# A change to a kernel

A Trainium2 kernel in raw Bass. Each change is traced through the code before it is run; then its result is given, and at the end why.

## The inputs

From the reference program:

~~~python
kernel_name = 'mk_xattn_ffn_d1_seqx_r4_b97ab6'
~~~

The reference program's inputs, by name, type and shape:

~~~text
x: float32 [32, 112, 256]
ctx_1024: float32 [32, 375, 256]
mask_1x1xSxS2_ik0: int32 [1, 1, 112, 375]
L0_xattn_Wq: float32 [256, 256]
L0_xattn_bq: float32 [256]
L0_xattn_Wk: float32 [256, 256]
L0_xattn_bk: float32 [256]
L0_xattn_Wv: float32 [256, 256]
L0_xattn_bv: float32 [256]
L0_xattn_Wo: float32 [256, 256]
L0_xattn_bo: float32 [256]
L0_ffn_router_w: float32 [8, 256]
L0_ffn_router_b: float32 [8]
L0_ffn_w1: float32 [8, 1024, 256]
L0_ffn_b1: float32 [8, 1024]
L0_ffn_w2: float32 [8, 256, 1024]
L0_ffn_b2: float32 [8, 256]
L0_ffn_ln_w: float32 [256]
L0_ffn_ln_b: float32 [256]
~~~

## The kernel

This version passes the check below. Parts that the changes do not touch are left out, as marked.

~~~python
from contextlib import ExitStack
import numpy as np
import concourse.bass as bass
from concourse import mybir
F32 = mybir.dt.float32
F16 = mybir.dt.float16
BF16 = mybir.dt.bfloat16
I32 = mybir.dt.int32
U32 = mybir.dt.uint32
ALU = mybir.AluOpType
ACT = mybir.ActivationFunctionType
AX = mybir.AxisListType
P = 128
B, S, T, D = 32, 112, 375, 256
PREPARED = (0, 3, 18, 25, 32)
H, DH = 16, 16
HALVES = D // P
CH = 3
KC = T // CH
PAIRS = H // 2
GROUPS = 4
HG = H // GROUPS
DV = DH + 1
SLOTS = GROUPS * CH
NA, NS = 3, 2
WS = 16.0
SCORE_SCALE = 1.0 / (WS * WS * DH ** 0.5)
MASKED = -float(2 ** 33)
LN1_EPS = 1e-5
E, F = 8, 1024
FC = F // P
WE = 256.0
LN2_EPS = 1e-5
PIECE = E * HALVES * F // B
TS = 256
NT = (2 * B * S + E * (TS - 1)) // TS
NB = NT * TS // P
WIDTHS = (S, E, P, B, NB, NT * E)
def split_steps(eng, step):
    def edge(i):
        step(i, i % 2, i + 1 < B, 0 <= i < B, 1 <= i <= B, 2 <= i <= B + 1, i >= 3, i + 2 < B, i + 3 < B)
    for i in (-1, 0, 1, 2, 3, 4):
        edge(i)
    pairs = (B - 3 - 5) // 2
    with eng.Fori(0, pairs) as j:
        for u in range(2):
            step(j * 2 + (5 + u), 1 - u, True, True, True, True, True, True, True)
    for i in range(5 + 2 * pairs, B + 3):
        edge(i)
def reached(eng, sem, count):
    if not isinstance(count, int) or count > 0:
        eng.wait_ge(sem, count)
def attention_block(nc, sems, ctx, t, keep_all, rows, w2_halves):
    sb = lambda name, shape, dt: ctx.enter_context(nc.sbuf_tensor(name, shape, dt))
    ps = lambda name, shape, dt: ctx.enter_context(nc.psum_tensor(name, shape, dt))
    sem = sems.new
    w2_halves = w2_halves.rearrange("k p b n -> b p k n")
    X, L = keep_all["X"], keep_all["logits"]
    w1h, w1l = (keep_all[n][:].rearrange("p e f d -> p (e f d)").rearrange("p (b n) -> p b n", b=B)
                for n in ("w1h", "w1l"))
    row_tiles = rows[1:1 + B * S, :].rearrange("(b s) n -> b s n", b=B)
    ident = sb("ident", [P, P], F32)
    sel = sb("sel", [KC + 1, P], BF16)
    parity = sb("parity", [P, 2], F32)
# ... lines 65 to 93 left out
    ROW = T + 2 * S
# ... lines 95 to 112 left out
    shift2 = sb("shift2", [S, 1], F32)
    xn2 = sb("xn2", [S, 2, D], F32)
    xt2 = sb("xt2", [P, 2 * HALVES, S], F16)
    rw32 = sb("rw32", [P, HALVES * E], F32)
# ... lines 117 to 122 left out
    def borrow(rows, *shape):
        size = int(np.prod(shape))
        taken[0] += size
        flat = scratch[0:rows, taken[0] - size:taken[0]]
        if len(shape) == 1:
            return flat
        names = "abc"[:len(shape)]
        return flat.rearrange(f"p ({' '.join(names)}) -> p {' '.join(names)}", **dict(zip(names, shape)))
# ... lines 131 to 141 left out
    JOBS = ["xT", "OT", "Q", "K0", "K1", "AT", "V01", "V2", "MT", "WO"]
    bank = {job: pj[n % 2] for n, job in enumerate(JOBS)}
# ... lines 144 to 146 left out
    JOB_AT = {"xT": 0, "OT": 0, "Q": 2, "K0": 3, "K1": 4, "AT": 5, "V01": 6, "V2": 7, "MT": 9, "WO": WO_AT}
# ... lines 148 to 181 left out
    def by_parity(b, u):
        return (b - u) * 8 + 16
    spill = nc.dram_tensor("spill", (2, 3, P, HALVES, ROW), F16, kind="Internal").ap()
    spill_read = [[[spill[u, r].rearrange("(q p) h n -> h p q n", p=32)[k] for k in range(HALVES)]
                   for r in range(3)] for u in range(2)]
    def in_stack(b, u):
        return (b - u) * 24 + 48
    def in_spill(b, u):
        return (b - u) * 48 + 96
    block = ctx.enter_context(nc.Block())
    @block.sync
    def _(sp):
        x_rows = t["x"].rearrange("b s d -> s b d")
        first = PREPARED[1]
        sp.dma_start(w32, t["wqkv"]).then_inc(loaded["w"], 16)
        for dst, src in ((mask_q, t["mask_q"]), (ident[:], t["ident"]), (parity[:], t["parity"]), (bqk[:], t["bqk"])):
            sp.dma_start(dst, src).then_inc(loaded["small"], 16)
        sp.dma_start(X[:, 0:first, :], x_rows[:, 0:first, :]).then_inc(loaded["x0"], 16)
        sp.dma_start(ct[:, 0, :], t["ctxT"][0]).then_inc(ct_in[0], 16)
        for dst, src in ((sel32, t["sel"]), (mask_k, t["mask_k"])):
            sp.dma_start(dst, src).then_inc(loaded["mask_k"], 16)
        sp.dma_start(ct[:, 1, :], t["ctxT"][1]).then_inc(ct_in[1], 16)
        sp.dma_start(X[:, first:B, :], x_rows[:, first:B, :]).then_inc(loaded["x"], 16)
        for dst, src in ((wo[:], t["wo"]), (bv[:], t["bv"]), (bo_row[:], t["bo"]), (rw32[:], t["router_w"]),
                         (rb[:], t["router_b"].to_broadcast([S, E]))):
            sp.dma_start(dst, src).then_inc(loaded["wo"], 16)
        sp.dma_start(keep_all["fixed"][:], t["fixed"]).then_inc(loaded["fixed"], 16)
        def step(i, u, project, find, attend, output, norm, split_next, load_next):
            if load_next:
                reached(sp, ct_hi, i + 2)
                reached(sp, ct_lo, i + 2)
                sp.wait_ge(loaded["x"], 16)
                sp.dma_start(ct[:, 1 - u, :], t["ctxT"][i + 3]).then_inc(ct_in[1 - u], 16)
            if attend:
                sp.wait_ge(loaded["x"], 16)
                sp.wait_ge(w_hi, i)
                sp.wait_ge(w_lo, i)
                sp.dma_start(w2_halves[i - 1], w2_out[:]).then_inc(w_stored, 16)
            if find:
                sp.dma_start(w_in[:], t["w12"][i]).then_inc(w_loaded, 16)
            if project:
                w = 1 - u
                if not isinstance(i, int) or i >= 1:
                    for k in range(HALVES):
                        sp.wait_ge(stacked[k][w], in_stack(i - 1, w))
                sp.wait_ge(q_hi, i + 2)
                for r in (0, 1):
                    sp.dma_start(spill[w, r, :, :, T:ROW], qh[:, w]).then_inc(spilled[w], 16)
                sp.wait_ge(q_lo, i + 2)
                sp.dma_start(spill[w, 2, :, :, T:ROW], ql[:, w]).then_inc(spilled[w], 16)
                for k in range(HALVES):
                    sp.wait_ge(k_hi[k], i + 2)
                for r in (0, 2):
                    sp.dma_start(spill[w, r, :, :, 0:T], kh[:, w]).then_inc(spilled[w], 16)
                if attend:
                    sp.wait_ge(b_scored[SLOTS // 2 - 1], i)
                for k in range(HALVES):
                    sp.wait_ge(k_lo[k], i + 2)
                sp.dma_start(spill[w, 1, :, :, 0:T], kl[:, w]).then_inc(spilled[w], 16)
                sp.wait_ge(spilled[w], in_spill(i + 1, w))
                for k in range(HALVES):
                    if attend and k == 1:
                        sp.wait_ge(b_scored[SLOTS - 1], i)
                    for r in range(3):
                        sp.dma_start(stack[32 * r:32 * r + 32, w, PAIRS // 2 * k:PAIRS // 2 * (k + 1), :],
                                     spill_read[w][r][k]).then_inc(stacked[k][w], 16)
            if norm:
                w = 1 - u
                sp.wait_ge(loaded["x"], 16)
                sp.wait_ge(n_made, i - 2)
                sp.dma_start(row_tiles[i - 3], xn2[:, w, :]).then_inc(n_stored[w], 16)
        sp.wait_ge(filled, 3)
        split_steps(sp, step)
# ... lines 255 to 257 left out
        sp.wait_ge(loaded["fixed"], 16)
    @block.gpsimd
    def _(pool):
        nc.gpsimd.memset(ones, 1.0).then_inc(filled, 1)
        nc.gpsimd.memset(minus_half[:], -0.5).then_inc(filled, 1)
        nc.gpsimd.memset(vt[:], 1.0).then_inc(filled, 1)
        def root1(k):
            lo, hi = PREPARED[k], PREPARED[k + 1]
            pool.wait_ge(varied1, k + 1)
            nc.gpsimd.tensor_tensor(rstd1[:, lo:hi, 0], ve1[:, lo:hi, 0], minus_half[:].to_broadcast([S, hi - lo]),
                                    ALU.pow).then_inc(rooted1, 1)
        pool.wait_ge(filled, 3)
        root1(0)
        pool.wait_ge(ready, 1)
        def split_context(b, u):
            pool.wait_ge(ct_hi, b + 1)
            if not isinstance(b, int) or b >= 2:
                pool.wait_ge(done["V2"], b - 1)
            nc.gpsimd.tensor_tensor(ctl[:, u, :, :].rearrange("p a t -> p (a t)"), ct[:, u, :],
                                    cth[:, u, :, :].rearrange("p a t -> p (a t)"), ALU.subtract).then_inc(ct_lo, 1)
        split_context(0, 0)
        def step(i, u, project, find, attend, output, norm, split_next, load_next):
            if project:
                w = 1 - u
                pool.wait_ge(q_biased, i + 2)
                reached(pool, q_lo, i + 1)
                f, fn, g = "p a r s -> p (a r s)", "p a n -> p (a n)", "p a r s -> p (a r) s"
                keep4 = keep[:].unsqueeze(1).to_broadcast([P, 4, S])
                nc.gpsimd.tensor_tensor(qm[:].rearrange(g), qf[:].rearrange(g), keep4,
                                        ALU.mult).then_inc(q_kept, 1)
                if not isinstance(i, int) or i >= 1:
                    pool.wait_ge(spilled[w], in_spill(i - 1, w))
                nc.gpsimd.tensor_tensor(qh[:, w].rearrange("p a (r s) -> p (a r) s", r=2), qf[:].rearrange(g), keep4,
                                        ALU.mult).then_inc(q_hi, 1)
                pool.wait_ge(q_kept, i + 2)
                pool.wait_ge(q_hi, i + 2)
                nc.gpsimd.tensor_tensor(ql[:, w].rearrange(fn), qm[:].rearrange(f), qh[:, w].rearrange(fn),
                                        ALU.subtract).then_inc(q_lo, 1)
            if norm:
                pool.wait_ge(varied, i - 2)
                nc.gpsimd.tensor_tensor(first_root[:], ve[:], minus_half[:], ALU.pow).then_inc(rooted, 1)
            if output:
                if isinstance(i, int) and i == 2:
                    pool.wait_ge(bo_set, 1)
                nc.gpsimd.tensor_tensor(X[:, i - 2, :], X[:, i - 2, :], bo_all[:], ALU.add).then_inc(xb_out, 1)
            if isinstance(i, int) and i == -1:
                split_context(1, 1)
            if split_next:
                if not isinstance(i, int) or i >= 0:
                    split_context(i + 2, u)
            if isinstance(i, int) and i + 2 < len(PREPARED) - 1:
                root1(i + 2)
        split_steps(pool, step)
    @block.scalar
    def _(act):
        act.wait_ge(ready, 1)
        def split_context(b, u):
            act.wait_ge(ct_in[u], (b // 2 + 1) * 16 if isinstance(b, int) else (b - u) * 8 + 16)
            if not isinstance(b, int) or b >= 2:
                act.wait_ge(done["V2"], b - 1)
            nc.scalar.copy(cth[:, u, :, :].rearrange("p a t -> p (a t)"), ct[:, u, :]).then_inc(ct_hi, 1)
# ... lines 319 to 400 left out
        split_steps(act, step)
    @block.vector
    def _(dve):
        count = [0]
        def tick(instruction):
            count[0] += 1
            instruction.then_inc(prep, 1)
            dve.wait_ge(prep, count[0])
        V = nc.vector
# ... lines 410 to 421 left out
        dve.wait_ge(filled, 3)
        V.tensor_scalar(keep_diag, ident[0:S, 0:S], keep_q[:], None, ALU.mult).then_inc(diag, 1)
        def x_stats(k):
            lo, hi = PREPARED[k], PREPARED[k + 1]
            dve.wait_ge(loaded["x0" if k == 0 else "x"], 16)
            for b in range(lo, hi):
                last = V.bn_stats(stats1[:, b, :], X[:, b, :])
            tick(last)
            for b in range(lo, hi):
                last = V.bn_aggr(mv1[:, b, :], stats1[:, b, :])
            tick(last)
            V.tensor_scalar(ve1[:, lo:hi, 0], mv1[:, lo:hi, 1], LN1_EPS, None, ALU.add).then_inc(varied1, 1)
        def x_scales(k):
            here = slice(PREPARED[k], PREPARED[k + 1])
            r, s, v = rstd1[:, here, 0], shift1[:, here, 0], ve1[:, here, 0]
            dve.wait_ge(rooted1, k + 1)
            tick(V.tensor_tensor(s, r, r, ALU.mult))
            tick(V.tensor_tensor(s, s, v, ALU.mult))
            tick(V.tensor_scalar(s, s, -0.5, 1.5, ALU.mult, ALU.add))
            tick(V.tensor_tensor(r, r, s, ALU.mult))
            tick(V.scalar_tensor_tensor(s, mv1[:, here, 0], -1.0, r, ALU.mult, ALU.mult))
# ... lines 443 to 446 left out
        def normalise(b, u):
            if not isinstance(b, int) or b >= 1:
                dve.wait_ge(done["xT"], b)
            V.tensor_scalar(xn[:], X[:, b, :], rstd1[:, b, :], shift1[:, b, :],
                            ALU.mult, ALU.add).then_inc(xn_made, 1)
        normalise(0, 0)
        V.memset(ot[:], 0.0).then_inc(ready, 1)
        def step(i, u, project, find, attend, output, norm, split_next, load_next):
# ... lines 455 to 463 left out
            for n in range(SLOTS):
# ... lines 465 to 494 left out
                if n == 8 and norm:
# ... lines 496 to 506 left out
                    if not isinstance(i, int) or i >= 5:
                        dve.wait_ge(n_stored[w], by_parity(i - 5, w))
                        dve.wait_ge(done["X2"], i - 4)
                    V.tensor_scalar(xn2[:, w, :], X[:, i - 3, :], rstd2[:], shift2[:], ALU.mult, ALU.add).then_inc(n_made, 1)
                if n == 9 and find:
                    dve.wait_ge(w_hi, i + 1)
# ... lines 513 to 553 left out
        dve.wait_ge(lg_out, B)
    @block.tensor
    def _(pe):
        MM = nc.tensor.matmul
        pe.wait_ge(diag, 1)
        pe.wait_ge(filled, 3)
        MM(pj[0][:, 0:S], ones, keep_diag, start=True, stop=True).then_inc(turned_prep, 1)
        def output_bias():
            pe.wait_ge(loaded["wo"], 16 * 5)
            MM(sbk[1][0:S, 0:D], ones[0:1, 0:S], bo_row[:], start=True, stop=False)
            for a in range(HALVES):
                last = MM(sbk[1][0:S, 0:D], bv[:, a:a + 1].to_broadcast([P, S]), wo[:, a, :], start=False,
                          stop=(a == HALVES - 1))
            last.then_inc(turned_prep, 1)
        pe.wait_ge(ready, 1)
        def project3(out, lhs, rhs):
            for a in range(HALVES):
                (lh, ll), (rh, rl) = lhs(a), rhs(a)
                MM(out, lh, rh, start=(a == 0), stop=False)
                MM(out, lh, rl, start=False, stop=False)
                last = MM(out, ll, rh, start=False, stop=(a == HALVES - 1))
            return last
        def step(i, u, project, find, attend, output, norm, split_next, load_next):
            w = 1 - u
            later = not isinstance(i, int)
            def bank_free(job):
# ... lines 580 to 591 left out
                if n % 2 == 0:
                    reached(pe, top_out, i if later else min(i, B))
                    if not later and i == 0:
                        pe.wait_ge(k_hi[1], 1)
                        pe.wait_ge(k_lo[1], 1)
                else:
                    reached(pe, x2_out, i - 2 if later else min(i - 2, B))
                    reached(pe, v_out[1], i if later else min(i, B))
                    if not later and i == 0:
                        pe.wait_ge(k_hi[0], 1)
                        pe.wait_ge(k_lo[0], 1)
            def find_max(h):
                if h % (H // 2) == 0:
                    pe.wait_ge(stacked[2 * h // H][u], in_stack(i, u))
                if h >= NA:
                    pe.wait_ge(a_top[h - NA], i + 1)
                elif later or i >= 1:
                    pe.wait_ge(a_top[max(g for g in range(H) if g % NA == h)], i)
                    if h < 2:
                        reached(pe, xt2_lo if h == 0 else lg_out, i - 3 if h == 0 else i - 4)
                q = (h % 2) * S
                MM(sa[h % NA][0:S, 0:T], stack[:, u, h // 2, T + q:T + q + S], stack[:, u, h // 2, 0:T],
                   start=True, stop=True).then_inc(a_scored[h], 1)
            def attend_scores(n):
                g, c = divmod(n, CH)
# ... lines 617 to 620 left out
                if n == 0:
                    pe.wait_ge(top_in, 16 * i)
                MM(sbk[n % NS][:, 0:HG * S].rearrange("p (h s) -> p h s", h=HG), sel[:], mb[:, w, g * HG:(g + 1) * HG, c, :],
                   start=True, stop=False)
                for q in range(2):
                    last = MM(sbk[n % NS][:, 2 * S * q:2 * S * (q + 1)], stack[:, w, 2 * g + q, KC * c:KC * c + P],
                              stack[:, w, 2 * g + q, T:ROW], start=False, stop=(q == 1))
                last.then_inc(b_scored[n], 1)
            def attend_values(n):
                g, c = divmod(n, CH)
                pe.wait_ge(b_exp[n], i)
                if n == 0:
                    pe.wait_ge(v_out[1], i)
                    reached(pe, ot_out, i - 1)
                for j in range(HG):
                    last = MM(ot[32 * j:32 * j + DV, g * S:(g + 1) * S], vt[:, w, c, HG * g + j, :],
                              pt[0:KC, n % 4, j * S:(j + 1) * S], start=(c == 0), stop=(c == CH - 1),
                              tile_position=(0, 32 * j))
                last.then_inc(b_pv[n], 1)
            def job(name):
                out = bank[name]
                if name == "xT" and project:
                    pe.wait_ge(xn_made, i + 2)
                    bank_free(name)
                    for a in range(HALVES):
                        last = nc.tensor.transpose(out[:, a * S:(a + 1) * S], xn[:, a * P:(a + 1) * P],
                                                   ident[0:S, 0:S])
                elif name == "OT" and output:
                    pe.wait_ge(ot_out, i - 1)
                    bank_free(name)
                    for g in range(GROUPS):
                        last = nc.tensor.transpose(out[0:S, g * P:(g + 1) * P], ots[:, g * S:(g + 1) * S], ident[:])
                elif name == "Q" and project:
                    pe.wait_ge(xt_lo, i + 2)
# ... lines 655 to 667 left out
                elif name == "AT" and output:
# ... lines 669 to 671 left out
                    for a in range(HALVES):
                        last = nc.tensor.transpose(out[:, a * S:(a + 1) * S], flat[:, a * P:(a + 1) * P],
                                                   ident[0:S, 0:S])
                elif name in ("V01", "V2") and find:
                    bank_free(name)
# ... lines 677 to 680 left out
                elif name == "MT" and find:
                    pe.wait_ge(a_top[H - 1], i + 1)
                    bank_free(name)
                    last = nc.tensor.transpose(out[0:H, 0:S], top[:, u, :], ident[0:S, 0:S])
                elif name == "WO" and output:
                    pe.wait_ge(att_out, i - 1)
                    bank_free(name)
                    for a in range(HALVES):
                        last = MM(out[0:S, 0:D], att[:, a, :], wo[:, a, :], start=(a == 0), stop=(a == HALVES - 1))
                else:
                    return
# ... lines 692 to 697 left out
            for n in range(SLOTS + 2):
# ... lines 699 to 713 left out
                if n == X2_AT and norm:
# ... lines 715 to 718 left out
                    for a in range(HALVES):
                        last = nc.tensor.transpose(turned2[:, a * S:(a + 1) * S], xn2[:, w, a * P:(a + 1) * P],
                                                   ident[0:S, 0:S])
                    last.then_inc(done["X2"], 1)
            if not later and i == 0:
                output_bias()
        def logits(b):
            pe.wait_ge(xt2_hi, b + 1)
            pe.wait_ge(xt2_lo, b + 1)
            reached(pe, lg_out, b)
            project3(logits_out, lambda a: (xt2[:, a, :], xt2[:, HALVES + a, :]),
                     lambda a: (rw[:, 0, a * E:(a + 1) * E], rw[:, 1, a * E:(a + 1) * E])).then_inc(done["LG"], 1)
# ... lines 731 to 733 left out
def route_block(nc, sems, ctx, t, keep, rows, w2_halves):
    sb = lambda name, shape, dt: ctx.enter_context(nc.sbuf_tensor(name, shape, dt))
    ps = lambda name, shape, dt: ctx.enter_context(nc.psum_tensor(name, shape, dt))
    sem = sems.new
    L, cw, tile_expert, take, put = (keep[k] for k in ("logits", "cw", "tile_expert", "take", "put"))
    fixed = keep["fixed"]
    before32, falling, counting, value, spare, tile_start = (
# ... lines 741 to 743 left out
    before = sb("before", [S, S], BF16)
# ... lines 745 to 747 left out
    m = [sb(f"m{k}", [S, B, 1], F32) for k in range(2)]
    first = sb("first", [S, B, 1], F32)
    both = sb("both", [S, B, E], BF16)
    count = [sb(f"count{k}", [S, B, E], F32) for k in range(2)]
# ... lines 752 to 775 left out
    listed, zero_row = sem("listed"), sem("zero_row")
    block = ctx.enter_context(nc.Block())
    @block.sync
    def _(sp):
        for n, name in enumerate(("w2h", "w2l")):
            for q in range(4):
                flat = keep[name][:].rearrange("p e f d -> p (e f d)").rearrange("p (q n) -> p q n", q=4)
                sp.dma_start(flat[:, q, :], w2_halves[n].rearrange("p (q b) n -> q p (b n)", q=4)[q]).then_inc(w2_in, 16)
        sp.wait_ge(ones_set, 2)
        sp.dma_start(rows[0:1, :], zeros[:]).then_inc(zero_row, 16)
        sp.wait_ge(zero_row, 16)
        sp.wait_ge(w2_in, 16 * 8)
    @block.gpsimd
    def _(pool):
        nc.gpsimd.memset(all_ones[:], 1.0).then_inc(ones_set, 1)
        nc.gpsimd.memset(zeros[:], 0.0).then_inc(ones_set, 1)
        for k in range(2):
            pool.wait_ge(block_marked, k + 1)
            nc.gpsimd.tensor_tensor(in_block[:, k], in_block[:, k], value.unsqueeze(2).to_broadcast([S, B, NB]),
                                    ALU.mult).then_inc(coded, 1)
    @block.scalar
    def _(act):
        act.wait_ge(gap, 1)
        nc.scalar.activation(m[1][:], m[1][:], ACT.Exp).then_inc(expd, 1)
    @block.tensor
    def _(pe):
        MM = nc.tensor.matmul
        pe.wait_ge(ones_set, 2)
        pe.wait_ge(picked, 1)
        MM(rank[0:S, 0:B * E], before[:], both[:].rearrange("p b e -> p (b e)"), start=True, stop=True)
        MM(total[0:S, 0:B * E], all_ones[:], both[:].rearrange("p b e -> p (b e)"), start=True,
           stop=True).then_inc(ranked, 1)
        for k in range(2):
            pe.wait_ge(row_marked, k + 1)
            pe.wait_ge(coded, k + 1)
            for b in range(B):
                half, n = divmod(b, B // 2)
                last = MM(lists[k][half][:, 0:NB], is_row[:, k, b, :], in_block[:, k, b, :], start=(n == 0),
                          stop=(n == B // 2 - 1))
            last.then_inc(listed, 1)
    @block.vector
    def _(dve):
        V = nc.vector
        done = [0]
        def tick(instruction):
            done[0] += 1
            instruction.then_inc(steps, 1)
            dve.wait_ge(steps, done[0])
        tick(V.tensor_copy(before[:], before32))
        wide = lambda a: a.to_broadcast([S, B, E])
        for k in range(2):
            tick(V.tensor_reduce(m[k][:], L[:], AX.X, ALU.max))
            tick(V.tensor_tensor(key[:], L[:], wide(m[k][:]), ALU.is_equal))
            tick(V.tensor_tensor(key[:], key[:], falling.unsqueeze(1).to_broadcast([S, B, E]), ALU.mult))
            tick(V.tensor_reduce(first[:], key[:], AX.X, ALU.max))
            tick(V.tensor_tensor(pick[k][:], key[:], wide(first[:]), ALU.is_equal))
            if k == 0:
                tick(V.scalar_tensor_tensor(L[:], pick[0][:], -3.0e38, L[:], ALU.mult, ALU.add))
# ... lines 834 to 877 left out
        tick(V.tensor_reduce(past_n[:], tile_start, AX.X, ALU.add))
        tick(V.tensor_scalar(past_n[:], past_n[:], float(E - 1), None, ALU.min))
        tick(V.tensor_copy(tile_expert[:], past_n[:].rearrange("p n o -> p (n o)")))
        dve.wait_ge(expd, 1)
        w = [cw[:, k, :].unsqueeze(2) for k in range(2)]
        tick(V.tensor_scalar(w[0], m[1][:], 1.0, None, ALU.add))
        tick(V.reciprocal(w[0], w[0]))
# ... lines 885 to 908 left out
def expert_steps(eng, step):
    def edge(i):
        step(i, i % 2, 0 <= i < NT, 1 <= i, i + 1 < NT, i + 2 < NT)
    for i in (-1, 0, 1, 2):
        edge(i)
    pairs = (NT - 5) // 2
    with eng.Fori(0, pairs) as j:
        for u in range(2):
            step(j * 2 + (3 + u), 1 - u, True, True, True, True)
    for i in range(3 + 2 * pairs, NT + 1):
        edge(i)
def expert_block(nc, sems, ctx, t, keep, rows, y):
    sb = lambda name, shape, dt: ctx.enter_context(nc.sbuf_tensor(name, shape, dt))
    ps = lambda name, shape, dt: ctx.enter_context(nc.psum_tensor(name, shape, dt))
    sem = sems.new
    w1h, w1l, w2h, w2l = (keep[n] for n in ("w1h", "w1l", "w2h", "w2l"))
    tile_expert, take, put, X = (keep[n] for n in ("tile_expert", "take", "put", "X"))
    SUB = TS // P
    ident = sb("ident3f", [P, P], F32)
    b1 = sb("b1", [P, E, FC], F32)
    b2 = sb("b2", [P, E, D], F32)
# ... lines 930 to 940 left out
    yb = [[ps(f"yb{u}{s}", [P, 512], F32) for s in range(SUB)] for u in range(2)]
    ident_in, loaded, biased = sem("e_ident_in"), sem("e_loaded"), sem("e_biased")
    rows_in = [sem(f"rows_in{u}") for u in range(2)]
    turned, x_hi, x_lo = sem("e_turned"), sem("x_hi"), sem("x_lo")
    FP = FC // 2
    h_done = [sem(f"h_done{k}") for k in range(FP)]
    h_gelu = [sem(f"h_gelu{k}") for k in range(FP)]
    h_hi = [sem(f"h_hi{k}") for k in range(FP)]
    h_lo = [sem(f"h_lo{k}") for k in range(FP)]
    y_done, y_out = sem("y_done"), sem("y_out")
    y_stored = [sem(f"y_stored{u}") for u in range(2)]
    take_first, take_set, put_set = sem("take_first"), sem("take_set"), sem("put_set")
    block = ctx.enter_context(nc.Block())
    def by_parity(b, u):
        return (b - u) * 8 * SUB + 16 * SUB
    def blocks(index, i):
        return index[:, i * SUB:(i + 1) * SUB] if isinstance(i, int) else index[:, bass.ds(i * SUB, SUB)]
    @block.sync
    def _(sp):
        sp.dma_start(ident[:], t["ident"]).then_inc(ident_in, 16)
        sp.dma_start(ln_b[:], t["ln_b"].to_broadcast([S, D])).then_inc(loaded, 16)
        sp.dma_start(b1[:], t["b1"]).then_inc(loaded, 16)
        sp.dma_start(b2[:].rearrange("p e d -> p (e d)"), t["b2"].to_broadcast([P, E * D])).then_inc(loaded, 16)
    @block.gpsimd
    def _(pool):
        def gather(i, u):
            if isinstance(i, int) and i < 2:
                nc.gpsimd.tensor_copy(take_now[:, u, :], blocks(take, i)).then_inc(take_first, 1)
                pool.wait_ge(take_first, i + 1)
            else:
                pool.wait_ge(turned, i - 1)
                nc.gpsimd.tensor_copy(take_now[:, u, :], blocks(take, i)).then_inc(take_set, 1)
                pool.wait_ge(loaded, 48)
                pool.wait_ge(take_set, i - 1)
            for s in range(SUB):
                nc.gpsimd.indirect_dma_start(xr[:, u, s, :], None, rows,
                                             bass.IndirectOffsetOnAxis(ap=take_now[:, u, s:s + 1], axis=0)).then_inc(rows_in[u], 16)
        def scatter(i, u):
            if not isinstance(i, int) or i >= 2:
                pool.wait_ge(y_stored[u], by_parity(i - 2, u))
            pool.wait_ge(y_out, i + 1)
            nc.gpsimd.tensor_copy(put_now[:, u, :], blocks(put, i)).then_inc(put_set, 1)
            pool.wait_ge(loaded, 48)
            pool.wait_ge(put_set, i + 1)
            for s in range(SUB):
                nc.gpsimd.indirect_dma_start(y, bass.IndirectOffsetOnAxis(ap=put_now[:, u, s:s + 1], axis=0),
                                             ys[:, u, s, :], None).then_inc(y_stored[u], 16)
        gather(0, 0)
        gather(1, 1)
        pool.wait_ge(loaded, 48)
        def step(i, u, first, second, turn, load):
            if load and (not isinstance(i, int) or i >= 0):
                gather(i + 2, u)
            if second:
                scatter(i - 1, 1 - u)
            if not isinstance(i, int) or 3 <= i < B + 3:
                nc.gpsimd.tensor_tensor(X[:, i - 3, :], X[:, i - 3, :], ln_b[:], ALU.add).then_inc(biased, 1)
        expert_steps(pool, step)
        pool.wait_ge(biased, B)
        for u in range(2):
            pool.wait_ge(y_stored[u], 16 * SUB * ((NT + 1 - u) // 2))
    @block.tensor
    def _(pe):
        MM = nc.tensor.matmul
        pe.wait_ge(ident_in, 16)
        expert = {}
        def step(i, u, first, second, turn, load):
            w = 1 - u
            if turn:
                pe.wait_ge(rows_in[w], by_parity(i + 1, w))
                reached(pe, x_lo, i + 1)
                for a in range(HALVES):
                    for s in range(SUB):
                        last = nc.tensor.transpose(tb[:, a * TS + s * P:a * TS + (s + 1) * P],
                                                   xr[:, w, s, a * P:(a + 1) * P], ident[:])
                last.then_inc(turned, 1)
            if first:
                e1 = pe.value_load(tile_expert[0:1, bass.ds(i, 1)], min_val=0, max_val=E - 1)
            if second:
                e2 = pe.value_load(tile_expert[0:1, bass.ds(i - 1, 1)], min_val=0, max_val=E - 1)
            if first:
                pe.wait_ge(x_hi, i + 1)
                pe.wait_ge(x_lo, i + 1)
            for f in range(FC):
                if first:
                    n = f // 2
                    bank = hb[n % 2]
                    if f % 2 == 0:
                        if n >= 2:
                            pe.wait_ge(h_gelu[n - 2], i + 1)
                        else:
                            reached(pe, h_gelu[n + FP - 2], i)
                    out = bank[:, (f % 2) * TS:(f % 2 + 1) * TS]
                    cols = slice(f * P, (f + 1) * P)
                    for a in range(HALVES):
                        MM(out, w1h[:, e1, a, cols], xt[:, u, a, :], start=(a == 0), stop=False)
                        MM(out, w1h[:, e1, a, cols], xt[:, u, HALVES + a, :], start=False, stop=False)
                        last = MM(out, w1l[:, e1, a, cols], xt[:, u, a, :], start=False, stop=(a == HALVES - 1))
                    if f % 2 == 1:
                        last.then_inc(h_done[n], 1)
                if second:
                    if f % 2 == 0:
                        pe.wait_ge(h_lo[f // 2], i)
                    if f == 0:
                        reached(pe, y_out, i - 2)
                    for s in range(SUB):
                        out = yb[w][s][:, 0:D]
                        tok = slice(s * P, (s + 1) * P)
                        MM(out, hh[:, w, f, tok], w2h[:, e2, f, :], start=(f == 0), stop=False)
                        MM(out, hh[:, w, f, tok], w2l[:, e2, f, :], start=False, stop=False)
                        last = MM(out, hl[:, w, f, tok], w2h[:, e2, f, :], start=False, stop=(f == FC - 1))
            if second:
                last.then_inc(y_done, 1)
        expert_steps(pe, step)
    @block.scalar
    def _(act):
        act.wait_ge(loaded, 48)
        def step(i, u, first, second, turn, load):
            if first:
                e1 = act.value_load(tile_expert[0:1, bass.ds(i, 1)], min_val=0, max_val=E - 1)
                for n in range(FP):
                    act.wait_ge(h_done[n], i + 1)
                    if n >= 2:
                        act.wait_ge(h_lo[n - 2], i + 1)
                    else:
                        reached(act, h_lo[n + FP - 2], i)
                    for k in range(2):
                        last = nc.scalar.activation(g[:, n % 2, k * TS:(k + 1) * TS], hb[n % 2][:, k * TS:(k + 1) * TS],
                                                    ACT.Gelu, bias=b1[:, e1, 2 * n + k:2 * n + k + 1], scale=1.0 / WE)
                    last.then_inc(h_gelu[n], 1)
        expert_steps(act, step)
    @block.vector
    def _(dve):
        V = nc.vector
        def step(i, u, first, second, turn, load):
            w = 1 - u
            if turn:
                dve.wait_ge(turned, i + 2)
                if not isinstance(i, int) or i >= 1:
                    dve.wait_ge(h_done[FP - 1], i)
                high, low = (xt[:, w, k * HALVES:(k + 1) * HALVES].rearrange("p q n -> p (q n)") for k in range(2))
                V.tensor_copy(high, tb[:]).then_inc(x_hi, 1)
                dve.wait_ge(x_hi, i + 2)
                V.tensor_tensor(low, tb[:], high, ALU.subtract).then_inc(x_lo, 1)
            if first:
                for n in range(FP):
                    dve.wait_ge(h_gelu[n], i + 1)
                    if n == 0 and (not isinstance(i, int) or i >= 2):
                        dve.wait_ge(y_done, i - 1)
                    high = hh[:, u, 2 * n:2 * n + 2, :].rearrange("p f t -> p (f t)")
                    V.tensor_copy(high, g[:, n % 2, :]).then_inc(h_hi[n], 1)
                    dve.wait_ge(h_hi[n], i + 1)
                    V.tensor_tensor(hl[:, u, 2 * n:2 * n + 2, :].rearrange("p f t -> p (f t)"), g[:, n % 2, :],
                                    high, ALU.subtract).then_inc(h_lo[n], 1)
            if second:
                e2 = dve.value_load(tile_expert[0:1, bass.ds(i - 1, 1)], min_val=0, max_val=E - 1)
                dve.wait_ge(y_done, i)
                if isinstance(i, int) and i == 1:
                    dve.wait_ge(loaded, 48)
                if not isinstance(i, int) or i >= 3:
                    dve.wait_ge(y_stored[w], by_parity(i - 3, w))
                for s in range(SUB):
                    last = V.scalar_tensor_tensor(ys[:, w, s, :], yb[w][s][:, 0:D], 1.0 / WE, b2[:, e2, :],
                                                  ALU.mult, ALU.add)
                last.then_inc(y_out, 1)
        expert_steps(dve, step)
def combine_block(nc, sems, ctx, t, keep, rows, y, out):
    sb = lambda name, shape, dt: ctx.enter_context(nc.sbuf_tensor(name, shape, dt))
    sem = sems.new
    X, cw = keep["X"], keep["cw"]
    LB = 4
    EDGES = (0, 8, 16, 26, 32)
    NG = len(EDGES) - 1
    y0 = sb("y0", [S, B, D], F32)
    y1 = sb("y1", [S, B, D], F32)
    xn2 = sb("xn2c", [S, B, D], F32)
    stats = sb("stats3", [S, B, 6], F32)
    mv = sb("mv3", [S, B, 2], F32)
    ve = sb("ve3", [S, B], F32)
    minus_half = sb("minus_half3", [S, B], F32)
    rstd = sb("rstd3", [S, B], F32)
    tmp = sb("tmp3", [S, B], F32)
    shift = sb("shift3", [S, B], F32)
    ln_w = sb("ln_w", [S, D], F32)
    loaded, half_set, aggregated, squared, centred = (sem(n) for n in (
        "c_loaded", "half_set", "aggregated", "squared", "centred"))
    y0_in, y1_in, xn_in = ([sem(f"{n}{g}") for g in range(B // LB)] for n in ("y0_in", "y1_in", "xn_in"))
    weighted, based, summed, stated, varied, rooted, refined, normed, scaled, final, stored = (sem("c_" + n) for n in (
        "weighted", "based", "summed", "stated", "varied", "rooted", "refined", "normed", "scaled", "final", "stored"))
    block = ctx.enter_context(nc.Block())
    y_read = [y[1 + k * B * S:1 + (k + 1) * B * S, :].rearrange("(g b s) d -> g s b d", b=LB, s=S) for k in range(2)]
    row_loads = rows[1:1 + B * S, :].rearrange("(g b s) d -> g s b d", b=LB, s=S)
    loads = lambda a: a.rearrange("(g b) s d -> g s b d", b=LB)
    group = lambda g: range(EDGES[g], EDGES[g + 1])
    cols = lambda g: slice(EDGES[g], EDGES[g + 1])
    LAST = NG - 1
    @block.sync
    def _(sp):
        for g in range(B // LB):
            here = slice(g * LB, (g + 1) * LB)
            sp.dma_start(y1[:, here, :], y_read[1][g]).then_inc(y1_in[g], 16)
            sp.dma_start(xn2[:, here, :], row_loads[g]).then_inc(xn_in[g], 16)
            sp.dma_start(y0[:, here, :], y_read[0][g]).then_inc(y0_in[g], 16)
            if g == 0:
                sp.dma_start(ln_w[:], t["ln_w"].to_broadcast([S, D])).then_inc(loaded, 16)
        for g in range(B // LB):
            sp.wait_ge(final, (g + 1) * LB)
            sp.dma_start(loads(out)[g], y0[:, g * LB:(g + 1) * LB, :]).then_inc(stored, 16)
        sp.wait_ge(stored, 16 * (B // LB))
    @block.scalar
    def _(act):
        def weight(g):
            for n in group(g):
                if n % LB == 0:
                    act.wait_ge(y1_in[n // LB], 16)
                nc.scalar.activation(y1[:, n, :], y1[:, n, :], ACT.Copy, scale=cw[:, 1, n:n + 1]).then_inc(weighted, 1)
        def normalise(g):
            act.wait_ge(refined, 4 * (g + 1))
            for n in group(g):
                nc.scalar.activation(y0[:, n, :], y0[:, n, :], ACT.Identity, scale=rstd[:, n:n + 1],
                                     bias=shift[:, n:n + 1]).then_inc(normed, 1)
        weight(0)
        weight(1)
        for g in range(2, NG):
            weight(g)
            normalise(g - 2)
        normalise(LAST - 1)
    @block.gpsimd
    def _(pool):
        def base(g):
            for n in group(g):
                if n % LB == 0:
                    pool.wait_ge(xn_in[n // LB], 16)
                pool.wait_ge(weighted, n + 1)
                nc.gpsimd.tensor_tensor(xn2[:, n, :], xn2[:, n, :], y1[:, n, :], ALU.add).then_inc(based, 1)
        def root(g):
            pool.wait_ge(varied, g + 1)
            nc.gpsimd.tensor_tensor(rstd[:, cols(g)], ve[:, cols(g)], minus_half[:, cols(g)], ALU.pow).then_inc(rooted, 1)
        def scale(g):
            for n in group(g):
                pool.wait_ge(normed, n + 1)
                nc.gpsimd.tensor_tensor(y0[:, n, :], y0[:, n, :], ln_w[:], ALU.mult).then_inc(scaled, 1)
        nc.gpsimd.memset(minus_half[:], -0.5).then_inc(half_set, 1)
        base(0)
        base(1)
        pool.wait_ge(half_set, 1)
        root(0)
        pool.wait_ge(loaded, 16)
        for g in range(2, NG):
            base(g)
            root(g - 1)
            scale(g - 2)
        root(LAST)
        scale(LAST - 1)
    @block.vector
    def _(dve):
        V = nc.vector
        def sum_and_stats(g):
            for n in group(g):
                if n % LB == 0:
                    dve.wait_ge(y0_in[n // LB], 16)
                dve.wait_ge(based, n + 1)
                V.scalar_tensor_tensor(y0[:, n, :], y0[:, n, :], cw[:, 0, n:n + 1], xn2[:, n, :], ALU.mult,
                                       ALU.add).then_inc(summed, 1)
                if n > EDGES[g]:
                    stats_of(n - 1)
            stats_of(n)
            for n in group(g):
                dve.wait_ge(stated, n + 1)
                last = V.bn_aggr(mv[:, n, :], stats[:, n, :])
            last.then_inc(aggregated, 1)
            dve.wait_ge(aggregated, g + 1)
            V.tensor_scalar(ve[:, cols(g)], mv[:, cols(g), 1], LN3_EPS, None, ALU.add).then_inc(varied, 1)
        def stats_of(n):
            dve.wait_ge(summed, n + 1)
            V.bn_stats(stats[:, n, :], y0[:, n, :]).then_inc(stated, 1)
        def refine(g):
            c = cols(g)
            dve.wait_ge(rooted, g + 1)
            V.tensor_tensor(tmp[:, c], rstd[:, c], rstd[:, c], ALU.mult).then_inc(squared, 1)
            dve.wait_ge(squared, g + 1)
            V.tensor_tensor(tmp[:, c], tmp[:, c], ve[:, c], ALU.mult).then_inc(refined, 1)
            dve.wait_ge(refined, 4 * g + 1)
            V.tensor_scalar(tmp[:, c], tmp[:, c], -0.5, 1.5, ALU.mult, ALU.add).then_inc(refined, 1)
            dve.wait_ge(refined, 4 * g + 2)
            V.tensor_tensor(rstd[:, c], rstd[:, c], tmp[:, c], ALU.mult).then_inc(refined, 1)
            dve.wait_ge(refined, 4 * g + 3)
            V.scalar_tensor_tensor(shift[:, c], mv[:, c, 0], -1.0, rstd[:, c], ALU.mult, ALU.mult).then_inc(refined, 1)
        def finish(g):
            for n in group(g):
                dve.wait_ge(scaled, n + 1)
                V.tensor_tensor(y0[:, n, :], y0[:, n, :], X[:, n, :], ALU.add).then_inc(final, 1)
        sum_and_stats(0)
        sum_and_stats(1)
        refine(0)
        for g in range(2, NG):
            sum_and_stats(g)
            refine(g - 1)
            finish(g - 2)
        refine(LAST)
        dve.wait_ge(refined, 4 * NG)
        dve.wait_ge(loaded, 16)
        for n in group(LAST):
            V.scalar_tensor_tensor(y0[:, n, :], y0[:, n, :], mv[:, n, 0:1], ln_w[:], ALU.subtract,
                                   ALU.mult).then_inc(centred, 1)
        finish(LAST - 1)
        for n in group(LAST):
            dve.wait_ge(centred, n + 1 - EDGES[LAST])
            V.scalar_tensor_tensor(y0[:, n, :], y0[:, n, :], rstd[:, n:n + 1], X[:, n, :], ALU.mult,
                                   ALU.add).then_inc(final, 1)
class Semaphores:
    def __init__(self, nc):
        self.nc, self.stack, self.made = nc, ExitStack(), []
    def new(self, name):
        self.made.append(self.stack.enter_context(self.nc.semaphore(name)))
        return self.made[-1]
    def __enter__(self):
        return self
    def __exit__(self, *error):
        if error[0] is not None:
            return
        with self.nc.Block() as block:
            @block.gpsimd
            def _(pool):
                numbers = sorted(s.num for s in self.made)
                starts = [n for n in numbers if n - 1 not in numbers]
                ends = [n for n in numbers if n + 1 not in numbers]
                for first, last in zip(starts, ends):
                    pool.sem_clear(range(first, last + 1))
        self.stack.close()
def program(nc, t, out):
    rows = nc.dram_tensor("rows", (1 + B * S, D), F32, kind="Internal").ap()
    y = nc.dram_tensor("y", (1 + 2 * B * S + NT * TS, D), F32, kind="Internal").ap()
    w2_halves = nc.dram_tensor("w2_halves", (2, P, B, PIECE), F16, kind="Internal").ap()
    with ExitStack() as hold:
        sb = lambda name, shape, dt, stack=hold: stack.enter_context(nc.sbuf_tensor(name, shape, dt))
        keep = {"cw": sb("cw", [S, 2, B], F32), "tile_expert": sb("tile_expert", [1, NT], I32),
                "take": sb("take", [P, NB], U32), "put": sb("put", [P, NB], U32),
                "logits": sb("logits", [S, B, E], F32), "fixed": sb("fixed", [P, sum(WIDTHS)], F32),
                "X": sb("X", [S, B, D], F32)}
        with ExitStack() as weights:
            for name in ("w1h", "w1l"):
                keep[name] = sb(name, [P, E, HALVES, F], F16, weights)
            with Semaphores(nc) as sems, ExitStack() as ctx:
                attention_block(nc, sems, ctx, t, keep, rows, w2_halves)
            for name in ("w2h", "w2l"):
                keep[name] = sb(name, [P, E, FC, D], F16, weights)
            with Semaphores(nc) as sems, ExitStack() as ctx:
                route_block(nc, sems, ctx, t, keep, rows, w2_halves)
            with Semaphores(nc) as sems, ExitStack() as ctx:
                expert_block(nc, sems, ctx, t, keep, rows, y)
        with Semaphores(nc) as sems, ExitStack() as ctx:
            combine_block(nc, sems, ctx, t, keep, rows, y, out)
def kernel(**inputs):
    import numpy as np
    import concourse.bacc as bacc
    from concourse.bass_utils import run_bass_kernel_spmd
    g = {k: np.asarray(v) for k, v in inputs.items()}
    halves = lambda w: w.T.reshape(HALVES, P, -1).transpose(1, 0, 2)
    column = lambda b: b.reshape(HALVES, P).T
    pieces = lambda w, blocks, n: w.transpose(0, 2, 1).reshape(E, blocks, P, n).transpose(2, 0, 1, 3).reshape(
        P, B, PIECE).transpose(1, 0, 2)
    mask = g["mask_1x1xSxS2_ik0"][0, 0]
    arrays = {
# ... lines 1305 to 1322 left out
    arrays = {k: np.ascontiguousarray(v) for k, v in arrays.items()}
    nc = bacc.Bacc("TRN2", target_bir_lowering=False, num_devices=1)
    t = {k: nc.dram_tensor("in_" + k, a.shape, mybir.dt.from_np(a.dtype), kind="ExternalInput").ap()
         for k, a in arrays.items()}
    out = nc.dram_tensor("out_0", (B, S, D), F32, kind="ExternalOutput").ap()
# ... lines 1328 to 1330 left out
def constants(np):
# ... lines 1332 to 1334 left out
    parts = (np.triu(np.ones((P, S)), 1), np.tile(np.arange(E, 0, -1), (P, 1)), np.tile(np.arange(P), (P, 1)),
             P * (np.arange(B) % (B // 2)) + rows[:, None] + 1,
             (1 + 2 * B * S + np.arange(NT * TS)).reshape(NB, P).T,
             np.tile(np.repeat(np.arange(NT) * TS, E), (P, 1)))
    fixed = np.concatenate(parts, 1).astype(f)
    return {
        "ident": np.eye(P, dtype=f),
        "sel": sel,
        "fixed": fixed,
# ... lines 1344 to 1346 left out
~~~

## The check

Each version is built for the chip and then run in the instruction-level simulator with its race detector on. The run must end, and the outputs must be finite and agree with the reference within bounds. A version can fail by a data race, a semaphore race, a deadlock, NaN or inf, wrong values, a read of memory that it has not written, or a refusal by the build. The simulator fills memory that was never written with NaN and refuses most reads of bytes that still belong to an earlier tile.

## Change 1, to the kernel above

~~~diff
--- before.py
+++ after.py
@@ -1006,6 +1006,10 @@
         expert = {}
         def step(i, u, first, second, turn, load):
             w = 1 - u
+            if first:
+                e1 = pe.value_load(tile_expert[0:1, bass.ds(i, 1)], min_val=0, max_val=E - 1)
+            if second:
+                e2 = pe.value_load(tile_expert[0:1, bass.ds(i - 1, 1)], min_val=0, max_val=E - 1)
             if turn:
                 pe.wait_ge(rows_in[w], by_parity(i + 1, w))
                 reached(pe, x_lo, i + 1)
@@ -1014,10 +1018,6 @@
                         last = nc.tensor.transpose(tb[:, a * TS + s * P:a * TS + (s + 1) * P],
                                                    xr[:, w, s, a * P:(a + 1) * P], ident[:])
                 last.then_inc(turned, 1)
-            if first:
-                e1 = pe.value_load(tile_expert[0:1, bass.ds(i, 1)], min_val=0, max_val=E - 1)
-            if second:
-                e2 = pe.value_load(tile_expert[0:1, bass.ds(i - 1, 1)], min_val=0, max_val=E - 1)
             if first:
                 pe.wait_ge(x_hi, i + 1)
                 pe.wait_ge(x_lo, i + 1)
@@ -1111,6 +1111,8 @@
     LB = 4
     EDGES = (0, 8, 16, 26, 32)
     NG = len(EDGES) - 1
+    BY_POOL = EDGES[1]
+    NB_PSUM, PER = 8, 2
     y0 = sb("y0", [S, B, D], F32)
     y1 = sb("y1", [S, B, D], F32)
     xn2 = sb("xn2c", [S, B, D], F32)
@@ -1122,6 +1124,10 @@
     tmp = sb("tmp3", [S, B], F32)
     shift = sb("shift3", [S, B], F32)
     ln_w = sb("ln_w", [S, D], F32)
+    ident = sb("ident_c", [S, S], F32)
+    banks = [ctx.enter_context(nc.psum_tensor(f"zb{k}", [S, PER * D], F32)) for k in range(NB_PSUM)]
+    base = [banks[n // PER % NB_PSUM][:, n % PER * D:(n % PER + 1) * D] for n in range(B)]
+    ident_in, final_pool = sem("c_ident_in"), sem("c_final_pool")
     loaded, half_set, aggregated, squared, centred = (sem(n) for n in (
         "c_loaded", "half_set", "aggregated", "squared", "centred"))
     y0_in, y1_in, xn_in = ([sem(f"{n}{g}") for g in range(B // LB)] for n in ("y0_in", "y1_in", "xn_in"))
@@ -1136,6 +1142,7 @@
     LAST = NG - 1
     @block.sync
     def _(sp):
+        sp.dma_start(ident[:], t["ident"][0:S, 0:S]).then_inc(ident_in, 16)
         for g in range(B // LB):
             here = slice(g * LB, (g + 1) * LB)
             sp.dma_start(y1[:, here, :], y_read[1][g]).then_inc(y1_in[g], 16)
@@ -1144,7 +1151,10 @@
             if g == 0:
                 sp.dma_start(ln_w[:], t["ln_w"].to_broadcast([S, D])).then_inc(loaded, 16)
         for g in range(B // LB):
-            sp.wait_ge(final, (g + 1) * LB)
+            if g * LB < BY_POOL:
+                sp.wait_ge(final_pool, min((g + 1) * LB, BY_POOL))
+            if (g + 1) * LB > BY_POOL:
+                sp.wait_ge(final, (g + 1) * LB - BY_POOL)
             sp.dma_start(loads(out)[g], y0[:, g * LB:(g + 1) * LB, :]).then_inc(stored, 16)
         sp.wait_ge(stored, 16 * (B // LB))
     @block.scalar
@@ -1165,14 +1175,20 @@
             weight(g)
             normalise(g - 2)
         normalise(LAST - 1)
+    @block.tensor
+    def _(pe):
+        MM = nc.tensor.matmul
+        pe.wait_ge(ident_in, 16)
+        for n in range(B):
+            if n % LB == 0:
+                pe.wait_ge(xn_in[n // LB], 16)
+            if n >= NB_PSUM * PER:
+                pe.wait_ge(summed, n - NB_PSUM * PER + 1)
+            MM(base[n], ident[:], xn2[:, n, :], start=True, stop=False)
+            pe.wait_ge(weighted, n + 1)
+            MM(base[n], ident[:], y1[:, n, :], start=False, stop=True).then_inc(based, 1)
     @block.gpsimd
     def _(pool):
-        def base(g):
-            for n in group(g):
-                if n % LB == 0:
-                    pool.wait_ge(xn_in[n // LB], 16)
-                pool.wait_ge(weighted, n + 1)
-                nc.gpsimd.tensor_tensor(xn2[:, n, :], xn2[:, n, :], y1[:, n, :], ALU.add).then_inc(based, 1)
         def root(g):
             pool.wait_ge(varied, g + 1)
             nc.gpsimd.tensor_tensor(rstd[:, cols(g)], ve[:, cols(g)], minus_half[:, cols(g)], ALU.pow).then_inc(rooted, 1)
@@ -1180,16 +1196,19 @@
             for n in group(g):
                 pool.wait_ge(normed, n + 1)
                 nc.gpsimd.tensor_tensor(y0[:, n, :], y0[:, n, :], ln_w[:], ALU.mult).then_inc(scaled, 1)
+        def finish(g):
+            for n in group(g):
+                pool.wait_ge(scaled, n + 1)
+                nc.gpsimd.tensor_tensor(y0[:, n, :], y0[:, n, :], X[:, n, :], ALU.add).then_inc(final_pool, 1)
         nc.gpsimd.memset(minus_half[:], -0.5).then_inc(half_set, 1)
-        base(0)
-        base(1)
         pool.wait_ge(half_set, 1)
         root(0)
         pool.wait_ge(loaded, 16)
         for g in range(2, NG):
-            base(g)
             root(g - 1)
             scale(g - 2)
+            if EDGES[g - 1] <= BY_POOL:
+                finish(g - 2)
         root(LAST)
         scale(LAST - 1)
     @block.vector
@@ -1200,7 +1219,7 @@
                 if n % LB == 0:
                     dve.wait_ge(y0_in[n // LB], 16)
                 dve.wait_ge(based, n + 1)
-                V.scalar_tensor_tensor(y0[:, n, :], y0[:, n, :], cw[:, 0, n:n + 1], xn2[:, n, :], ALU.mult,
+                V.scalar_tensor_tensor(y0[:, n, :], y0[:, n, :], cw[:, 0, n:n + 1], base[n], ALU.mult,
                                        ALU.add).then_inc(summed, 1)
                 if n > EDGES[g]:
                     stats_of(n - 1)
@@ -1236,7 +1255,8 @@
         for g in range(2, NG):
             sum_and_stats(g)
             refine(g - 1)
-            finish(g - 2)
+            if EDGES[g - 1] > BY_POOL:
+                finish(g - 2)
         refine(LAST)
         dve.wait_ge(refined, 4 * NG)
         dve.wait_ge(loaded, 16)
~~~

### Trace

1. The diff, hunk by hunk.
   - Expert block, PE: the two `value_load`s of `tile_expert` move above the `turn` transposes.
   - Combine block, setup: `BY_POOL` = 8, `NB_PSUM, PER = 8, 2`; SBUF tile `ident_c` [112,112] F32; PSUM tiles `zb0..7` [112,512] F32; list `base` of 32 slices; semaphores `ident_in`, `final_pool`.
   - Sync: an ident load, and split waits before the stores.
   - New PE stream: two matmuls per n, with waits on `ident_in`, `xn_in`, `summed`, `weighted`, incrementing `based`.
   - Pool: `base(g)` is removed and `finish(g)` for group 0 is added.
   - DVE: the sum reads `base[n]` instead of `xn2[:, n, :]`, and `finish(0)` is dropped.

2. Moved `value_load`s. `tile_expert` is written by DVE in the route block, which has ended before the expert block opens. At i = -1, `first` and `second` are both false, so nothing is loaded. At i = 0 only e1 is loaded, and at i = NT only e2. No line in the expert block writes `tile_expert`, and the transposes use neither register. The move changes only timing.

3. Space. `zb` tiles take 512*4 = 2048 bytes, one bank each, so eight fill PSUM's 8 banks exactly. The expert block's PSUM tiles belong to its own `ctx`, closed before the combine block. SBUF grows by 448 bytes per partition, after the w1/w2 tiles have been released. Each matmul output is 256 fp32 and stays within one bank.

4. Operands. `MM(base[n], ident[:], xn2[:, n, :])` has K = 112, M = 112, N = 256, all fp32 in SBUF, with a PSUM output. Identity is symmetric, so the product is `xn2` itself, and the second matmul adds `y1`. On DVE, `in0` is `y0` in SBUF, the scalar `cw` is in SBUF, and only `base[n]` is in PSUM. That respects the limit of one PSUM tensor input.
   `ident` is written by the first sync DMA and PE waits `ident_in` 16; `t["ident"]` is 128x128, so the slice is in bounds.

5. Accumulation flags. Is a partial sum lost when a bank's second slice starts? PE order is base[0] start, base[0] stop, base[1] start, base[1] stop. A group is complete before the next one's `start=True` clears the bank's bits, and clearing does not alter data. Values stay right by this route.

6. Removed block and its waits. Pool's `base` waited `xn_in[n // LB]` and `weighted` n+1; both now stand on PE. `based` has PE as its sole incrementer, in program order, 1..32. `weighted` comes only from ACT, so `weighted >= n+1` covers `y1[:, n, :]`. Pool still waits `half_set` before `root(0)`.

7. Final counts. Pool's loop at g = 2 tests EDGES[1] = 8 <= 8, so `finish(0)` gives `final_pool` 8; at g = 3, EDGES[2] = 16 fails. DVE at g = 2 tests 8 > 8, skipped; at g = 3 it runs `finish(1)` for 8 increments. Then `finish(2)` gives 10 and the last group 6, 24 in all. Sync waits `final_pool` 4 and 8 for stores 0 and 1, then `final` 4, 8, ..., 24 for stores 2 to 7. The counts match. Pool's `finish(0)` reads `y0` after `scaled >= n+1`, which covers its own preceding write.

8. Deadlock? PE at n = 16 needs `summed` 1, and DVE's first sum needs `based` 1. PE at n = 31 needs `summed` 16, produced in `sum_and_stats(1)`, before `refine(0)`. Pool's `root(0)` needs `varied` 1 from `sum_and_stats(0)`. `scale(0)` needs `normed`, which follows `refine(0)`. DVE's `refine(1)` needs `root(1)`, which precedes `scale(0)` on Pool. No cycle appears.

9. PSUM sharing. Which slices share a bank? `banks[n // PER % NB_PSUM]`: n = 0 and 1 are both bank 0 (columns 0-255 and 256-511), n = 2 and 3 bank 1, n = 14 and 15 bank 7, n = 16 and 17 bank 0 again. All use partitions 0-111, hence the same quadrants.
   First trip: PE finishes base[0] and raises `based` to 1. DVE passes `dve.wait_ge(based, n + 1)` with n = 0 and reads bank 0. PE's next instruction is `MM(base[1], ident[:], xn2[:, 1, :], start=True, ...)`. At n = 1 the `xn_in` test (1 % 4) is false, and the `summed` test (1 >= 16) is false. So that matmul has no wait at all; the later `weighted` 2 guards only the second matmul. It writes bank 0 with nothing ordering it against DVE's read of base[0].

10. Could another line order them? DVE's read of n = 0 needs `y0_in[0]` and `based` 1, neither of which implies that PE has finished n = 1. PE's n = 1 does not look at `summed`. Disjoint columns do not help: the Trainium skill's PSUM page states that a TensorE write and a VectorE read in the same bank and quadrant collide whatever the address, and that the hardware neither arbitrates nor stalls.

11. Middle and wrap. At n = 5, PE writes bank 2 while DVE may read base[4] in bank 2, the same gap. At n = 16, PE waits `summed` 16 - 16 + 1 = 1, which covers base[0] alone. DVE may still be reading base[1] in bank 0, so the reuse wait is also one slice short for the bank. The exact slice being overwritten is protected, since base[16] replaces base[0]; only the bank neighbour is not.
    The last pair, n = 30 and 31, shares bank 7 with base[14] and base[15]. For n = 30 PE waits `summed` 15, leaving base[15] open.

12. Contrast with the expert block in the same program: `h_done` is raised only at `f % 2 == 1`, after both halves of an `hb` bank are written, and `h_gelu` only after both halves are read. There readers and writer never share a bank. In the combine block, signalling per half bank loses that separation.

13. Weighing. Semaphore counts, values, space and the moved register loads all hold. The fault is PE's write of an odd n against DVE's read of the even n in the same bank, first open at n = 0/1, with no wait between. It exists in the program's ordering rather than on one unlucky schedule. The forecast is a PSUM bank conflict reported as a race. The remaining doubt is whether the detector judges PSUM by bank or by bytes, since the bytes themselves are ordered.

Verdict before the run: it fails with a data race (chance of passing: 14 in 100).

### Result

The version failed with a data race.

~~~text
PsumBankConflict: PSUM bank conflict (core 0): DVE READ(zb0) and the earlier PE WRITE(zb0) both use PSUM bank 0, partitions 0-31, and nothing orders them: the earlier instruction is PE instruction #8726 and engine DVE is only synchronized with PE instructions through #8724.
Prior Instruction I-8976 :  PE Matmult wait:S[c_weighted]>=2 out=[dt.float32@zb0_set+256:[[512, 112], [1, 256]]] in=[dt.float32@y1_set+256:[[8192, 112], [1, 256]], dt.float32@ident_c_set:[[112, 112], [1, 112]]] start_tensor_calc=False stop_tensor_calc=True tile_size=(128, 128) tile_position=(0, 0)  update:S[c_based]++1
Current Instruction I-9175 : DVE TensorScalarPtr wait:S[c_based]>=1 out=[dt.float32@y0_set:[[8192, 112], [1, 256]]] in=[dt.float32@y0_set:[[8192, 112], [1, 256]], dt.float32@cw_set:[[64, 112], [1, 1]], dt.float32@zb0_set:[[512, 112], [1, 256]]] op0=AluOpType.mult reverse0=False op1=AluOpType.add reverse1=False apply_transpose=False is_tensor_scalar_addr=False is_scalar_tensor_tensor=True is_tensor_tensor_scan=False negate_second_output=False  update:S[c_summed]++1
~~~

## Trying a fix

Step 9 found it: `DVE READ(zb0)`, I-9175, waits `c_based` >= 1, while I-8976, PE's second matmul of n = 1 at `zb0_set+256`, is #8726; DVE is synchronized only through #8724. Step 11's reuse wait is equally one slice short. Both waits must cover whole banks.

~~~diff
--- before.py
+++ after.py
@@ -1184,5 +1184,5 @@
                 pe.wait_ge(xn_in[n // LB], 16)
             if n >= NB_PSUM * PER:
-                pe.wait_ge(summed, n - NB_PSUM * PER + 1)
+                pe.wait_ge(summed, (n // PER + 1 - NB_PSUM) * PER)
             MM(base[n], ident[:], xn2[:, n, :], start=True, stop=False)
             pe.wait_ge(weighted, n + 1)
@@ -1219,5 +1219,5 @@
                 if n % LB == 0:
                     dve.wait_ge(y0_in[n // LB], 16)
-                dve.wait_ge(based, n + 1)
+                dve.wait_ge(based, (n // PER + 1) * PER)
                 V.scalar_tensor_tensor(y0[:, n, :], y0[:, n, :], cw[:, 0, n:n + 1], base[n], ALU.mult,
                                        ALU.add).then_inc(summed, 1)
~~~

DVE reads a bank only after `based` counts both its slices, and PE rewrites it only after `summed` counts both reads. All of `EDGES` are even, so no wait reaches into a later group. PE's n = 30 needs `summed` 16, whose reads need only `based` 16, so no cycle appears. The remaining risk is a second fault that the bank conflict hid, in the split final counts or the fp32 identity matmuls; both look sound. Chance of passing: 91 in 100.

The patched version passed the check.

The pass confirms that whole-bank waits clear the check; the patched version was not run on a chip. The fault is cured with two slices per bank kept. Given up is overlap within a bank: DVE's even sum now waits for PE's odd slice too. No run tested the `summed` change alone. The forecast's "whose reads need only `based` 16" omits `dve.wait_ge(y0_in[n // LB], 16)`, which adds no cycle.

## Why change 1 failed

The deciding rule is in the Trainium skill's PSUM page: two engines in one bank and quadrant collide even at disjoint columns, and colliding reads mostly return wrong data. Before the change, Pool added into `xn2` in SBUF and DVE read it there, so these sums touched no PSUM bank, and a wait per n was enough. A chip would likely be harmed whenever the two accesses overlap in time; not run.

The trace in hindsight. The forecast before the first run was right. Step 9 decided it: bank 0 for n = 0 and 1, and no `summed` wait below n = 16. Its "It writes bank 0 with nothing ordering it" was said, rightly, of the first matmul of n = 1; the message names the second, which waits `weighted` 2; that wait concerns ACT, so the pair is equally unordered.

Step 12's "There readers and writer never share a bank" holds only of one moment in time. PE and ACT do use the same `hb` banks; `h_done` and `h_gelu` keep their accesses apart in time.

The result settles step 13's doubt: the detector judges by bank and partitions. Step 11's short wrap wait was not what the message reported; the patched version mends it as well, with `summed` 2 at n = 16 and 16 at n = 30.

To carry over. When a change packs two results into one PSUM bank, on the same quadrants, and signals each separately, check that a wait orders the write of the second against the other engine's read of the first. Either the writer waits for that read, or, as in the patch, the reader waits until both are written. Disjoint columns do not separate them.
